# A change to a kernel

A Trainium2 kernel in raw Bass. Each change is traced through the code before it is run; then its result is given, and at the end why.

## The inputs

From the reference program:

~~~python
kernel_name = 'mk_decoder_postln_d1_seqx_r8_e9cbe8'
~~~

The reference program's inputs, by name, type and shape:

~~~text
x: float32 [8, 128, 128]
ctx_1024: float32 [8, 128, 128]
L0_attn_qkv_w: float32 [384, 128]
L0_attn_qkv_b: float32 [384]
L0_attn_proj_w: float32 [128, 128]
L0_attn_proj_b: float32 [128]
L0_attn_rel_emb: float32 [16, 199, 8]
L0_xattn_wq: float32 [128, 128]
L0_xattn_wk: float32 [128, 128]
L0_xattn_wv: float32 [128, 128]
L0_xattn_wo: float32 [128, 128]
L0_ffn_router_w: float32 [64, 128]
L0_ffn_correction_bias: float32 [64]
L0_ffn_up_w: float32 [64, 128, 64]
L0_ffn_down_w: float32 [64, 64, 128]
L0_ffn_shared_up_w: float32 [128, 256]
L0_ffn_shared_down_w: float32 [256, 128]
~~~

## The kernel

This version passes the check below. Parts that the changes do not touch are left out, as marked.

~~~python
from contextlib import ExitStack
import concourse.bass as bass
from concourse import mybir
F32 = mybir.dt.float32
BF16 = mybir.dt.bfloat16
F16 = mybir.dt.float16
F32R = mybir.dt.float32r
ALU = mybir.AluOpType
ACT = mybir.ActivationFunctionType
AX = mybir.AxisListType
NB, L, D = 8, 128, 128
H, HD = 16, 8
NG, GH = 4, 4
MAX_REL = 100
NREL = 2 * MAX_REL - 1
REL0 = L - MAX_REL
NEG = 1.0e8
# ... lines 18 to 30 stand in the diff
NU = NB * NG
STAGES = 2 * NU
LT = 2
LV = LT + 1
# ... lines 35 to 53 stand in the diff
         + [f"bias{n}" for n in range(L // 4)]
         + ["kc0", "kc1"])
def by_vector(task):
    if task.startswith("bias"):
        i = 4 * int(task[4:])
        return i < REL0 or i >= MAX_REL
    return task in ("w_self", "rel", "v0", "v1")
def out_count(task, vector):
    return sum(by_vector(t) == vector for t in TASKS[:TASKS.index(task) + 1])
# ... lines 63 to 68 stand in the diff
    v = probs_by_vector(U)
    return v, sum(probs_by_vector(n) == v for n in range(U + 1))
def decoder_layer(nc, x, ctx_in, qkv_w, qkv_b, proj_w, proj_b, rel_emb, wq, wk, wv, wo,
                  router_w, corr, up_w, down_w, sh_up, sh_down, out):
    with ExitStack() as ctx:
        def sb(name, shape, dt=F32):
            return ctx.enter_context(nc.sbuf_tensor(name, shape, dt))
        def sem(name):
            return ctx.enter_context(nc.semaphore(name))
        ps = [ctx.enter_context(nc.psum_tensor(f"bank{n}", [128, 512], F32)) for n in range(8)]
        with ExitStack() as first:
            def sb1(name, shape, dt=F32):
                return first.enter_context(nc.sbuf_tensor(name, shape, dt))
# ... lines 82 to 88 left out
        w_hi = sb("w_hi", [128, 2, E * IM], F32R)
        w_lo = sb("w_lo", [128, 2, E * IM], F32R)
        x2_hi = sb("x2_hi", [128, NB * L], F32R)
        x2_lo = sb("x2_lo", [128, NB * L], F32R)
        sh_hi = sb("sh_hi", [128, 2, NSH * 128], F32R)
        sh_lo = sb("sh_lo", [128, 2, NSH * 128], F32R)
        with ExitStack() as second:
            def sb2(name, shape, dt=F32):
                return second.enter_context(nc.sbuf_tensor(name, shape, dt))
            k_bd = sb2("k_bd", [128, 2, 2, GH, L], F32R)
# ... lines 99 to 118 stand in the diff
        rel_raw = sb("rel_raw", [128, 2, D])
        qkvb_col = sb("qkvb_col", [128, 3])
        kb_col = sb("kb_col", [128, 1])
        vb_row = sb("vb_row", [128, D])
        pb_row = sb("pb_row", [128, D])
        corr_row = sb("corr_row", [128, E])
        shared = sb("shared", [128, 2, NSH * 128])
        w_t = sb("w_t", [128, 4, D])
        wc_t = sb("wc_t", [128, 4, D])
        rw_t = sb("rw_t", [128, E])
        rel_t = sb("rel_t", [128, 2 * L])
        x_t = sb("x_t", [128, NB * L])
        q_t = sb("q_t", [128, NB * L])
        kc_t = sb("kc_t", [128, NB * L])
        v_aug = sb("v_aug", [128, 2, NB, H, NV])
# ... lines 134 to 141 stand in the diff
        o_norm = sb("o_norm", [128, 2, D])
        on_t = sb("on_t", [128, 2, D])
        res = sb("res", [128, 2, D])
# ... lines 145 to 152 left out
        r_exp = sb("r_exp", [128, HB, E])
        r_one = sb("r_one", [128, HB, E])
        score = sb("score", [128, HB, E])
        biased = sb("biased", [128, HB, E])
# ... lines 157 to 162 left out
        masked = sb("masked", [128, HB, E])
        etop = sb("etop", [128, HB, 8])
        erep = sb("erep", [128, HB, E])
        chosen = sb("chosen", [128, HB, E])
        weight = sb("weight", [128, HB, E])
        wsum = sb("wsum", [128, HB])
# ... lines 169 to 177 stand in the diff
        y_mom = sb("y_mom", [128, HB, 2])
        y_ln = sb("y_ln", [128, HB])
        y_rstd = sb("y_rstd", [128, HB])
# ... lines 181 to 186 left out
        consts_made = sem("consts_made")
        pads_made = sem("pads_made")
# ... lines 189 to 193 left out
        lo_ready = sem("lo_ready")
# ... lines 195 to 198 left out
        pv_done = sem("pv_done")
        back_ready = sem("back_ready")
        ont_ready = sem("ont_ready")
        proj_ready = sem("proj_ready")
        xt_ready = sem("xt_ready")
        q_ready = sem("q_ready")
# ... lines 205 to 211 stand in the diff
        heads_split = sem("heads_split")
        qc_split = sem("qc_split")
        bank_zero = sem("bank_zero")
# ... lines 215 to 219 left out
        pt_out_v = sem("pt_out_v")
        on_ready = sem("on_ready")
        mom_ready = sem("mom_ready")
# ... lines 223 to 229 stand in the diff
        ymom_ready = sem("ymom_ready")
        y_done = sem("y_done")
        out_a = sem("out_a")
# ... lines 233 to 236 left out
        ont_out = sem("ont_out")
        rstd_ready = sem("rstd_ready")
        xt_out = sem("xt_out")
# ... lines 240 to 247 stand in the diff
        block = ctx.enter_context(nc.Block())
        def bank_of(task):
            return ps[PREP_BANKS[TASKS.index(task) % len(PREP_BANKS)]]
        def wait_split(eng, n):
            eng.wait_ge(w_split_v, min(n + 1, BY_POOL))
            if n >= BY_POOL:
                eng.wait_ge(w_split_p, n + 1 - BY_POOL)
        @block.sync
        def _(sp):
            sp.dma_start(w_raw[:, 0:3, :], qkv_w.rearrange("(c r) d -> r c d", r=128)).then_inc(ld["w"], 16)
            sp.dma_start(w_raw[:, 3, :], proj_w).then_inc(ld["w2"], 16)
            for f in range(2):
                sp.dma_start(x_tok[:, f * HB:(f + 1) * HB, :],
                             x[f * HB:(f + 1) * HB].rearrange("b i d -> i b d")).then_inc(ld[f"x{f}"], 16)
            sp.dma_start(qkvb_col[:, :], qkv_b.rearrange("(c r) -> r c", r=128),
                         allow_slow_non_contiguous=True).then_inc(ld["qkvb"], 16)
            rel_v = rel_emb.rearrange("h m d -> m h d")
            sp.dma_start(rel_raw[:, 0, :].rearrange("m (h d) -> m h d", h=H), rel_v[0:128]).then_inc(ld["rel"], 16)
            sp.dma_start(rel_raw[0:NREL - 128, 1, :].rearrange("m (h d) -> m h d", h=H),
                         rel_v[128:NREL]).then_inc(ld["rel2"], 16)
            sp.dma_start(ctx_tok[:, :, :], ctx_in.rearrange("b i d -> i b d")).then_inc(ld["ctx"], 16)
            sp.dma_start(vb_row[:, :], qkv_b[2 * D:3 * D].partition_broadcast(128)).then_inc(ld["vb"], 16)
            for n, w in enumerate((wq, wk, wv, wo)):
                sp.dma_start(wc_raw[:, n, :], w).then_inc(ld[f"c{n}"], 16)
            sp.dma_start(pb_row[:, :], proj_b.partition_broadcast(128)).then_inc(ld["pb"], 16)
            sp.dma_start(rw_raw[:, :], router_w).then_inc(ld["rw"], 16)
            sp.dma_start(corr_row[:, :], corr.partition_broadcast(128)).then_inc(ld["corr"], 16)
            sp.dma_start(shared[:, 0, :], sh_up).then_inc(ld["sup"], 16)
            sp.dma_start(shared[:, 1, :].rearrange("p (c d) -> p c d", c=NSH),
                         sh_down.rearrange("(c i) d -> i c d", c=NSH)).then_inc(ld["sdn"], 16)
            for n in range(NB):
                if n == 0:
                    sp.wait_ge(task_done, TASKS.index(f"bias{L // 4 - 1}") + 1)
                if n >= 2:
                    wait_split(sp, n - 2)
                way, cols = piece(n)
                if way == 0:
                    sp.dma_start(incoming[:, n % 2, :].rearrange("p (e i) -> p e i", i=IM),
                                 up_w[cols.start // IM:cols.stop // IM].rearrange("e d i -> d e i"))\
                        .then_inc(ld[f"piece{n % 2}"], 16)
                else:
                    sp.dma_start(incoming[:, n % 2, :].rearrange("p (c d) -> p c d", d=D),
# ... lines 290 to 295 stand in the diff
            sp.wait_ge(stored, 32)
        @block.gpsimd
        def _(pool):
            chain = [0]
            def link(ins):
                chain[0] += 1
                ins.then_inc(pool_chain, 1)
                pool.wait_ge(pool_chain, chain[0])
            link(nc.gpsimd.memset(ident[:, :], 0.0))
            nc.gpsimd.affine_select(out=ident[:, :], in_=ident[:, :], compare_op=ALU.not_equal, fill=1.0,
# ... lines 306 to 312 stand in the diff
            nc.gpsimd.affine_select(out=head_mask[:, :], in_=head_mask[:, :], compare_op=ALU.is_ge, fill=0.0,
                                    base=HD - 1, pattern=[[HD, H]], channel_multiplier=-1).then_inc(masks_made, 1)
            nc.gpsimd.memset(rel_t[:, :], 0.0).then_inc(pads_made, 1)
            nc.gpsimd.memset(v_aug[:, :, :, :, HD:NV], 1.0).then_inc(pads_made, 1)
            link(nc.gpsimd.memset(rel_mask[:, :], 0.0))
            link(nc.gpsimd.affine_select(out=rel_mask[:, :], in_=rel_mask[:, :], compare_op=ALU.is_ge, fill=-NEG,
                                         base=MAX_REL - 1, pattern=[[1, L]], channel_multiplier=-1))
            nc.gpsimd.affine_select(out=rel_mask[:, :], in_=rel_mask[:, :], compare_op=ALU.is_ge, fill=-NEG,
                                    base=MAX_REL - 1, pattern=[[-1, L]], channel_multiplier=1).then_inc(masks_made, 1)
            link(nc.gpsimd.memset(causal[:, :], 0.0))
            nc.gpsimd.affine_select(out=causal[:, :], in_=causal[:, :], compare_op=ALU.is_ge, fill=CAUSAL,
                                    base=0, pattern=[[-1, L]], channel_multiplier=1).then_inc(consts_made, 1)
            nc.gpsimd.memset(eps_col[:, :], EPS).then_inc(consts_made, 1)
            nc.gpsimd.memset(gscore[:, :, 8:16], -3.0e38).then_inc(consts_made, 1)
            nc.gpsimd.memset(glist[:, :, TOPG:8], -3.0e38).then_inc(consts_made, 1)
# ... lines 328 to 330 left out
            pool.wait_ge(task_done, TASKS.index("x1") + 1)
            nc.gpsimd.tensor_tensor(x_tok[:, :, :], x_tok[:, :, :],
                                    pb_row[:, :].unsqueeze(1).broadcast_to([128, NB, D]), ALU.add).then_inc(xb_made, 1)
            for B in range(2 * NB):
                b, r = B % NB, B % 2
                cols = slice(b * L, (b + 1) * L)
                if B >= 2:
                    pool.wait_ge(scores_ready, 4 * (B - 1))
                if B == 0:
                    pool.wait_ge(groups_made, 2)
                    pool.wait_ge(task_done, TASKS.index(f"bias{L * 3 // 16 - 1}") + 1)
                if B in (0, NB):
                    pool.wait_ge(heads_split, 2 if B == 0 else 3)
                for part, keys in enumerate((k_hi if B < NB else kc_hi, k_t if B < NB else kc_t)):
                    nc.gpsimd.tensor_tensor(k_bd[:, part, r], keys[:, cols].unsqueeze(1).broadcast_to([128, GH, L]),
                                            slot_mask[:, :].unsqueeze(2).broadcast_to([128, GH, L]),
                                            ALU.mult).then_inc(qk_ready, 1)
                if B >= NB:
                    pool.wait_ge(qc_split, b + 1)
                for part, queries in enumerate((q_hi, q_t)):
                    nc.gpsimd.tensor_tensor(q_bd[:, part, r], queries[:, cols].unsqueeze(1).broadcast_to([128, NG, L]),
                                            group_mask[:, :].unsqueeze(2).broadcast_to([128, NG, L]),
                                            ALU.mult).then_inc(qk_ready, 1)
                if B >= NB:
# ... lines 355 to 359 left out
                    way, cols = piece(b)
                    pool.wait_ge(ld[f"piece{b % 2}"], 16 * (b // 2 + 1))
                    nc.gpsimd.tensor_copy(w_hi[:, way, cols], incoming[:, b % 2]).then_inc(w_high, 1)
                    if b >= BY_POOL:
# ... lines 364 to 378 stand in the diff
                        cols = slice(b * L, (b + 1) * L)
                        pool.wait_ge(xt_out, NB + b + 1)
                        nc.gpsimd.tensor_tensor(x2_lo[:, cols], x2_t[:, cols], x2_hi[:, cols],
                                                ALU.subtract).then_inc(x2_split, 1)
                if k >= 0:
                    pool.wait_ge(hi_ready, k + 1)
                    if k >= R:
                        pool.wait_ge(down_done, k - R + 1)
                    nc.gpsimd.tensor_tensor(unit_lo[:, k % R], unit[:, k % 3], unit_hi[:, k % R],
                                            ALU.subtract).then_inc(lo_ready, 1)
        @block.tensor
        def _(pe):
            def start(task):
                n = TASKS.index(task)
# ... lines 393 to 396 left out
            def transposes(task, blocks, rows=128):
                start(task)
                for n, src in enumerate(blocks):
                    cols = src.shape[0]
# ... lines 401 to 460 left out
            pe.wait_ge(consts_made, 1)
            pe.wait_ge(pads_made, 4)
            def product(bank, w, act, first, last):
                for n, (a, b) in enumerate(((0, 0), (1, 0), (0, 1))):
                    ins = nc.tensor.matmul(bank, w[a], act[b], start=(first and n == 0), stop=(last and n == 2),
                                           skip_group_check=True)
                return ins
# ... lines 468 to 488 left out
            def wait_probs(U):
                v, n = probs_copied(U)
                pe.wait_ge(pt_out_v if v else pt_out_a, n)
            def transpose_probs(U):
# ... lines 493 to 495 left out
                for h4 in range(GH):
                    last = nc.tensor.transpose(ps[BP][:, h4 * L:(h4 + 1) * L],
                                               probs[:, U % 3, h4 * L:(h4 + 1) * L], ident[:, :])
                last.then_inc(probst_ready, 1)
            def values_of(U):
                B, g = U // NG, U % NG
# ... lines 502 to 504 left out
                for h4 in range(GH):
                    last = nc.tensor.matmul(ps[BO][32 * h4:32 * h4 + NV, g * L:(g + 1) * L],
                                            v_aug[:, B // NB, B % NB, g * GH + h4, :],
                                            probs_t[:, U % 3, h4 * L:(h4 + 1) * L], start=True, stop=True)
                last.then_inc(pv_done, 1)
            def back(B):
# ... lines 511 to 513 left out
                for g in range(NG):
                    last = nc.tensor.transpose(ps[BM][:, g * 128:(g + 1) * 128], o_t[:, B % 2, g * 128:(g + 1) * 128],
                                               ident[:, :])
                last.then_inc(back_ready, 1)
            def turn_outputs(B):
# ... lines 519 to 525 stand in the diff
                pe.wait_ge(qc_out, B + 1) if B < NB else pe.wait_ge(logit_exp, B - NB + 1)
            def output_projection(B):
                pe.wait_ge(ont_out, B + 1)
# ... lines 529 to 533 left out
                nc.tensor.matmul(ps[BX][:, 0:D], on_t[:, B % 2, :], w, start=True, stop=True)\
                    .then_inc(proj_ready, 1)
            def turn_tokens(B):
# ... lines 537 to 543 stand in the diff
                b = B % NB
                pe.wait_ge(xt_out, B + 1)
                pe.wait_ge(mom_ready, min(B + 2, 2 * NB))
                if B == 2 * NB - 1:
                    read_tokens(B - 1)
                if B < NB:
                    nc.tensor.matmul(ps[BX][:, 0:L], wc_t[:, 0, :], x1_t[:, b % 2, :], start=True, stop=True)\
                        .then_inc(q_ready, 1)
                else:
# ... lines 553 to 593 stand in the diff
                if k == 0:
                    pe.wait_ge(ot_out, 2 * NB)
                if k == CH:
                    pe.wait_ge(ct_out, 2)
                if c >= 0:
                    w = [t[:, 1, c * 128:(c + 1) * 128] for t in (w_hi, w_lo)]
                else:
                    w = [t[:, 1, (c + NSH) * 128:(c + NSH + 1) * 128] for t in (sh_hi, sh_lo)]
                product(ps[(BO, BN)[f]][:, :], w, (unit_hi[:, k % R], unit_lo[:, k % R]), c == -NSH,
                        c == NPAIR - 1).then_inc(down_done, 1)
            def turn_y(f):
# ... lines 605 to 609 left out
                for n in range(HB):
                    last = nc.tensor.transpose(ps[BM][:, n * D:(n + 1) * D], y_t[:, n * L:(n + 1) * L], ident[:, :])
                last.then_inc(yback_ready, 1)
            for s in range(STEPS):
                k = s - MOE0
                if s < STAGES:
                    scores(s)
                if 0 <= k < 2 * CH:
# ... lines 618 to 625 stand in the diff
                        part((s - m) // NG)
                if 0 <= s - LT < STAGES:
                    transpose_probs(s - LT)
                if 0 <= s - LV < STAGES:
                    values_of(s - LV)
                if k == CH + LD + 2:
# ... lines 632 to 636 left out
        def _(act):
            chain = [0]
            def link(ins):
                chain[0] += 1
                ins.then_inc(a_chain, 1)
                act.wait_ge(a_chain, chain[0])
            act.preload_act_table_set("natural_log_exp_and_others")
            def done(task):
                act.wait_ge(task_done, TASKS.index(task) + 1)
                return bank_of(task)[:, :]
            nc.scalar.copy(x_t[:, 0:HT], done("x0")).then_inc(out_a, 1)
            nc.scalar.copy(x_t[:, HT:], done("x1")).then_inc(out_a, 1)
            act.wait_ge(ld["qkvb"], 16)
            nc.scalar.activation(q_t[:, 0:HT], done("q0"), ACT.Identity, bias=qkvb_col[:, 0:1]).then_inc(out_a, 1)
            nc.scalar.activation(q_t[:, HT:], done("q1"), ACT.Identity, bias=qkvb_col[:, 0:1]).then_inc(out_a, 1)
            link(nc.scalar.mul(kb_col[:, :], qkvb_col[:, 1:2], SCALE))
            for f in range(2):
                nc.scalar.activation(k_t[:, f * HT:(f + 1) * HT], done(f"k{f}"), ACT.Identity, bias=kb_col[:, :],
                                     scale=SCALE).then_inc(out_a, 1)
            nc.scalar.copy(wc_t[:, :, :].rearrange("p c d -> p (c d)"), done("w_cross")).then_inc(out_a, 1)
            nc.scalar.copy(ctx_t[:, 0:HT], done("ctx0")).then_inc(out_a, 1)
            nc.scalar.copy(ctx_t[:, HT:], done("ctx1")).then_inc(out_a, 1)
# ... lines 659 to 661 left out
            nc.scalar.copy(rw_t[:, :], done("w_router")[:, 0:E]).then_inc(out_a, 1)
            for n in range(L // 4):
                if not by_vector(f"bias{n}"):
                    nc.scalar.copy(pos[:, :, 4 * n:4 * n + 4],
                                   done(f"bias{n}").rearrange("p (i r) -> p r i", i=4)).then_inc(out_a, 1)
            nc.scalar.mul(kc_t[:, 0:HT], done("kc0"), SCALE).then_inc(out_a, 1)
            nc.scalar.mul(kc_t[:, HT:], done("kc1"), SCALE).then_inc(out_a, 1)
            act.wait_ge(consts_made, 4)
            def exps(U):
# ... lines 671 to 673 left out
                for h4 in range(GH):
                    last = nc.scalar.activation(probs[:, U % 3, h4 * L:(h4 + 1) * L],
                                                ps[BS[U % 3]][:, h4 * L:(h4 + 1) * L], ACT.Exp,
                                                bias=neg_max[:, U % 4, h4:h4 + 1])
                last.then_inc(exp_done, 1)
            def probs_out(U):
                act.wait_ge(probst_ready, U + 1)
                if U >= 3:
                    act.wait_ge(pv_done, U - 2)
                nc.scalar.copy(probs_t[:, U % 3, :], ps[BP][:, :]).then_inc(pt_out_a, 1)
            def outputs_out(B):
                act.wait_ge(pv_done, NG * (B + 1))
                if B >= 2:
                    act.wait_ge(back_ready, B - 1)
                nc.scalar.copy(o_t[:, B % 2, :], ps[BO][:, :]).then_inc(ot_out, 1)
            def turned_out(B):
# ... lines 690 to 692 left out
                nc.scalar.copy(on_t[:, B % 2, :], ps[BN][:, 0:128]).then_inc(ont_out, 1)
            def deviation(B):
                act.wait_ge(mom_ready, B + 1)
                link(nc.scalar.activation(ln_var[:, B % 2], moments[:, B % 2, 1:2], ACT.Ln, bias=eps_col[:, :]))
                nc.scalar.activation(rstd[:, B % 2], ln_var[:, B % 2], ACT.Exp, scale=-0.5).then_inc(rstd_ready, 1)
            def tokens_out(B):
# ... lines 699 to 705 left out
                if B >= NB:
                    nc.scalar.copy(x2_hi[:, b * L:(b + 1) * L], ps[BN][:, 0:D])
                nc.scalar.copy(dst, ps[BN][:, 0:D]).then_inc(xt_out, 1)
            def queries_out(B):
                b = B % NB
                if B < NB:
                    act.wait_ge(q_ready, b + 1)
                    act.wait_ge(qk_ready, 4 * (b + 1))
                    nc.scalar.activation(q_hi[:, b * L:(b + 1) * L].bitcast(F32R), ps[BX][:, 0:L], ACT.Identity)
                    nc.scalar.copy(qc_t[:, b * L:(b + 1) * L], ps[BX][:, 0:L]).then_inc(qc_out, 1)
                else:
                    act.wait_ge(logit_ready, b + 1)
                    if b in (HB, HB + 2):
                        act.wait_ge(exp_read, (b - HB) // 2 + 1)
                    nc.scalar.activation(r_exp[:, b % HB, :], ps[BX][:, 0:E], ACT.Exp, scale=-1.0)\
# ... lines 721 to 738 stand in the diff
                    act.wait_ge(yback_ready, 1)
                nc.scalar.copy(y_t[:, :], ps[(BO, BN)[f]][:, :]).then_inc(y_out_t, 1)
            def y_deviation(f):
                act.wait_ge(ymom_ready, f + 1)
                link(nc.scalar.activation(y_ln[:, :], y_mom[:, :, 1], ACT.Ln, bias=eps_col[:, :]))
                nc.scalar.activation(y_rstd[:, :], y_ln[:, :], ACT.Exp, scale=-0.5).then_inc(yrstd_ready, 1)
            for s in range(STEPS):
                k = s - MOE0
                for m, part in ((M - 1, outputs_out), (M + TURN + 1, turned_out), (M + TOKENS + 1, tokens_out),
# ... lines 748 to 753 stand in the diff
                    probs_out(s - LT)
                if s < STAGES:
                    exps(s)
                if 0 <= k < 2 * CH:
                    squares(k)
                if (s - M - PROJ - 1) % NG == 0 and 0 <= (s - M - PROJ - 1) // NG < 2 * NB:
                    deviation((s - M - PROJ - 1) // NG)
                if k == CH + LD:
                    y_copy(0)
                if k == CH + LD + 5:
# ... lines 764 to 767 left out
        def _(dve):
            chain = [0]
            def link(ins):
                chain[0] += 1
                ins.then_inc(v_chain, 1)
                dve.wait_ge(v_chain, chain[0])
            def mark(ins):
                chain[0] += 1
                ins.then_inc(v_chain, 1)
# ... lines 777 to 779 left out
            def done(task):
                dve.wait_ge(task_done, TASKS.index(task) + 1)
                return bank_of(task)[:, :]
            nc.vector.memset(ps[BO][:, :], 0.0).then_inc(bank_zero, 1)
            dve.wait_ge(masks_made, 1)
            nc.vector.tensor_reduce(slot_mask[:, :], head_mask[:, :].rearrange("p (g h) -> p h g", g=NG),
                                    AX.X, ALU.add).then_inc(groups_made, 1)
            nc.vector.tensor_reduce(group_mask[:, :], head_mask[:, :].rearrange("p (g h) -> p g h", g=NG),
                                    AX.X, ALU.add).then_inc(groups_made, 1)
            nc.vector.tensor_copy(w_t[:, :, :].rearrange("p c d -> p (c d)"), done("w_self")).then_inc(out_v, 1)
            dve.wait_ge(pads_made, 3)
            nc.vector.tensor_copy(rel_t[:, REL0:REL0 + NREL], done("rel")[:, 0:NREL]).then_inc(out_v, 1)
            def spread_queries(c):
                if c >= 2:
                    dve.wait_ge(task_done, TASKS.index(f"bias{8 * (c - 1) - 1}") + 1)
# ... lines 795 to 802 left out
            def values_out(half):
                nc.vector.tensor_tensor(v_aug[:, 0, half * HB:(half + 1) * HB, :, 0:HD],
                                        done(f"v{half}").rearrange("p (b h d) -> p b h d", b=HB, h=H),
                                        vb_row[:, :].rearrange("p (h d) -> p h d", h=H).unsqueeze(1)
                                        .broadcast_to([128, HB, H, HD]), ALU.add).then_inc(out_v, 1)
            def bias_out(n):
                nc.vector.tensor_tensor(pos[:, :, 4 * n:4 * n + 4], done(f"bias{n}").rearrange("p (i r) -> p r i", i=4),
                                        rel_mask[:, 4 * n:4 * n + 4].unsqueeze(1).broadcast_to([128, H * NB, 4]),
                                        ALU.add).then_inc(out_v, 1)
# ... lines 812 to 818 left out
            for n in range(L // 4):
# ... lines 820 to 823 left out
                if n == 10:
                    dve.wait_ge(out_a, out_count("k1", False))
                    split_heads(k_hi, k_t, slice(0, NB * L)).then_inc(heads_split, 1)
                if n == 17:
                    dve.wait_ge(spread_ready, 4)
                    split_heads(q_hi, q_t, slice(0, NB * L)).then_inc(heads_split, 1)
# ... lines 830 to 837 left out
            def probs_out(U):
                dve.wait_ge(probst_ready, U + 1)
                if U >= 3:
                    dve.wait_ge(pv_done, U - 2)
                nc.vector.tensor_copy(probs_t[:, U % 3, :], ps[BP][:, :]).then_inc(pt_out_v, 1)
# ... lines 843 to 851 left out
            def residual(B):
# ... lines 853 to 855 left out
                base = (x_tok if B < NB else x1_tok)[:, B % NB, :]
# ... lines 857 to 859 left out
            def layer_norm(B):
                dve.wait_ge(rstd_ready, B + 1)
                dst = (x1_tok if B < NB else x2_tok)[:, B % NB, :]
                nc.vector.tensor_scalar(dst, res[:, B % 2, :], moments[:, B % 2, 0:1], rstd[:, B % 2, :],
                                        ALU.subtract, ALU.mult).then_inc(x_norm, 1)
            def route(q, part):
                seqs = BATCHES[q][0]
                size, first = len(seqs), seqs[0] % HB
                all_n = slice(first, first + size)
                settle()
                if part == 0:
                    dve.wait_ge(logit_exp, seqs[-1] + 1)
# ... lines 872 to 897 left out
                if part == 8:
                    link(nc.vector.tensor_tensor(gkeep[:, all_n, :], grep[:, all_n, 0:EG],
                                                 gscore[:, all_n, 0:EG], ALU.not_equal))
                    mark(nc.vector.tensor_tensor(
                        masked[:, all_n, :].rearrange("p n (g e) -> p (n g) e", g=EG),
                        biased[:, all_n, :].rearrange("p n (g e) -> p (n g) e", g=EG),
                        gkeep[:, all_n, :].rearrange("p n g -> p (n g)").unsqueeze(2)
                        .broadcast_to([128, size * EG, ES]),
                        ALU.mult))
                if part == 9:
                    for n in range(first, first + size):
                        last = nc.vector.max(etop[:, n, :], masked[:, n, :])
                    mark(last)
                if part == 10:
                    for n in range(first, first + size):
                        last = nc.vector.match_replace(erep[:, n, :], etop[:, n, :], masked[:, n, :], 3.0e38)
                    link(last)
                    mark(nc.vector.tensor_tensor(chosen[:, all_n, :], erep[:, all_n, :], masked[:, all_n, :],
                                                 ALU.not_equal))
                if part == 11:
                    link(nc.vector.tensor_tensor(weight[:, all_n, :], score[:, all_n, :], chosen[:, all_n, :],
                                                 ALU.mult))
                    link(nc.vector.tensor_reduce(wsum[:, all_n], weight[:, all_n, :], AX.X, ALU.add))
                    link(nc.vector.tensor_scalar(wsum1[:, all_n], wsum[:, all_n], 1e-20, None, ALU.add))
# ... lines 922 to 938 stand in the diff
                    dve.wait_ge(shared_high, 1)
                    nc.vector.tensor_tensor(sh_lo[:, :, :], shared[:, :, :], sh_hi[:, :, :], ALU.subtract)
                way, cols = piece(n)
                nc.vector.tensor_tensor(w_lo[:, way, cols], incoming[:, n % 2], w_hi[:, way, cols],
# ... lines 943 to 963 stand in the diff
                        last = nc.vector.bn_stats(y_stats[:, n, :], y_res[:, n, :])
                    link(last)
                    for n in range(HB):
# ... lines 967 to 972 left out
                link(nc.vector.tensor_tensor(y_res[:, :, :].rearrange("p n d -> p (n d)"), ps[BM][:, :],
                                             x2_tok[:, f * HB:(f + 1) * HB, :].rearrange("p n d -> p (n d)"), ALU.add))
            def y_norm(f):
                dve.wait_ge(yrstd_ready, f + 1)
                for n in range(HB):
                    last = nc.vector.tensor_scalar(y_out[:, f * HB + n, :], y_res[:, n, :], y_mom[:, n, 0:1],
                                                   y_rstd[:, n:n + 1], ALU.subtract, ALU.mult)
                last.then_inc(y_done, 1)
            for s in range(STEPS):
                k = s - MOE0
                for m, part in ((M + BACK + 1, normalise), (M + PROJ + 1, residual), (M + NORM, layer_norm)):
                    if (s - m) % NG == 0 and 0 <= (s - m) // NG < 2 * NB:
                        part((s - m) // NG)
                if s < STAGES:
                    maxima(s)
                if 0 <= s - LT < STAGES and probs_by_vector(s - LT):
# ... lines 989 to 997 stand in the diff
                if (s - M - USE - 3) % NG == 0 and 0 <= (s - M - USE - 3) // NG < NB:
                    b = (s - M - USE - 3) // NG
                    dve.wait_ge(qc_out, b + 1)
                    nc.vector.tensor_tensor(q_t[:, b * L:(b + 1) * L], q_t[:, b * L:(b + 1) * L],
                                            q_hi[:, b * L:(b + 1) * L], ALU.subtract).then_inc(qc_split, 1)
                if (s - NG * NB - 2) % NG == 0 and 0 <= (s - NG * NB - 2) // NG < BY_POOL:
                    split_weights((s - NG * NB - 2) // NG)
                if k == CH + LD + 3:
                    y_residual(0, 0)
                if k == CH + LD + 4:
# ... lines 1008 to 1015 stand in the diff
_INS = ["x", "ctx_1024", "L0_attn_qkv_w", "L0_attn_qkv_b", "L0_attn_proj_w", "L0_attn_proj_b", "L0_attn_rel_emb",
        "L0_xattn_wq", "L0_xattn_wk", "L0_xattn_wv", "L0_xattn_wo", "L0_ffn_router_w", "L0_ffn_correction_bias",
        "L0_ffn_up_w", "L0_ffn_down_w", "L0_ffn_shared_up_w", "L0_ffn_shared_down_w"]
def kernel(**inputs):
# ... lines 1020 to 1025 left out
    for name in _INS:
        a = _np.ascontiguousarray(inputs[name])
        arrays[f"in_{name}"] = a
        args.append(nc.dram_tensor(f"in_{name}", a.shape, _mybir.dt.from_np(a.dtype), kind="ExternalInput").ap())
    args.append(nc.dram_tensor("out_0", (NB, L, D), F32, kind="ExternalOutput").ap())
# ... lines 1031 to 1033 left out
~~~

## The check

Each version is built for the chip and then run in the instruction-level simulator with its race detector on. The run must end, and the outputs must be finite and agree with the reference within bounds. A version can fail by a data race, a semaphore race, a deadlock, NaN or inf, wrong values, a read of memory that it has not written, or a refusal by the build. The simulator fills memory that was never written with NaN and refuses most reads of bytes that still belong to an earlier tile.

## Change 1, to the kernel above

~~~diff
--- before.py
+++ after.py
@@ -18,13 +18,13 @@
 CAUSAL = -1.0e30
 SCALE = float(HD) ** -0.5
 EPS = 1e-5
+TINY = 1e-18
 E, TOPK, EG, TOPG = 64, 8, 8, 4
 ES = E // EG
 IM = 64
 NPAIR = E // 2
 NSH = 2
 ROUTE_SCALE = 2.5
-LO = 4096.0
 HB = 4
 HT = HB * L
 NV = HD + 1
@@ -35,19 +35,24 @@
 M = LV + NG + 1
 MOE0 = STAGES + LV
 CH = NPAIR + NSH
+ROOTS, ROOT_RING = 2, 5
+ROOT_SETS = NPAIR // ROOTS
 LD = 4
 STEPS = MOE0 + 2 * CH + LD
 R = LD + 1
 PARTS = 14
 BACK, TURN, PROJ, TOKENS, USE = 0, 2, 4, 8, 10
 NORM = 7
-BATCHES = [(range(0, 2), 2), (range(2, 4), 3.5), (range(4, 8), 0.875)]
+BATCHES = [(range(0, 2), 2), (range(2, 4), 3.5), (range(4, 8), 1.2)]
 ROUTE0 = [NG * (NB + seqs[-1]) + M + USE + 2 for seqs, _ in BATCHES]
-CT = [ROUTE0[1] + 5, ROUTE0[2] + 17]
+def part_step(q, part):
+    return ROUTE0[q] + int(min(part, PARTS - 2) / BATCHES[q][1]) + (part == PARTS - 1)
+ROOTS_AT = [part_step(q, PARTS - 1) for q in range(len(BATCHES))]
+CT = [ROOTS_AT[1], ROOTS_AT[2] + 1]
 BY_POOL = 6
 REST2 = 2 * NB
 BS, BX, BP, BO, BM, BN = (1, 4, 0), 2, 3, 5, 6, 7
-BH, BC = (0, 1), (3, 4)
+BH = (0, 1, 3, 4)
 PREP_BANKS = [0, 1, 2, 3, 4, 6, 7]
 TASKS = (["w_self", "x0", "x1", "q0", "q1", "rel", "k0", "k1", "v0", "v1", "w_cross", "ctx0", "ctx1",
           "vc0", "vc1", "w_router"]
@@ -63,6 +68,9 @@
 def piece(n):
     size = 2 * E * IM // NB
     return n // (NB // 2), slice(n % (NB // 2) * size, (n % (NB // 2) + 1) * size)
+def units_before(sets):
+    f, m = sets // ROOT_SETS, sets % ROOT_SETS
+    return f * CH + (NSH + m * ROOTS if m else 0)
 def probs_by_vector(U):
     return U % (2 if U < NU else 4) == 0
 def probs_copied(U):
@@ -99,20 +107,20 @@
             q_bd = sb2("q_bd", [128, 2, 2, NG, L], F32R)
             kc_hi = sb2("kc_hi", [128, NB * L])
             incoming = sb2("incoming", [128, 2, 2 * E * IM // NB])
-        relu_sb = sb("relu_sb", [128, HT])
-        sq = sb("sq", [128, 2, HT])
+            probs = sb2("probs", [128, 3, 512])
+            probs_t = sb2("probs_t", [128, 3, 512])
+        roots = sb("roots", [128, ROOT_RING, ROOTS, HT])
+        scaled = sb("scaled", [128, 3, HT])
         unit = sb("unit", [128, 3, HT])
         unit_hi = sb("unit_hi", [128, R, HT], F32R)
         unit_lo = sb("unit_lo", [128, R, HT], F32R)
         ident = sb("ident", [128, 128])
         identb = sb("identb", [128, 128], BF16)
-        ident_h = sb("ident_h", [128, 128], F16)
         head_mask = sb("head_mask", [128, H])
         slot_mask = sb("slot_mask", [128, GH])
         group_mask = sb("group_mask", [128, NG])
         rel_mask = sb("rel_mask", [128, L])
         causal = sb("causal", [128, L], BF16)
-        select = sb("select", [128, NPAIR, 2, IM], F16)
         x_tok = sb("x_tok", [128, NB, D])
         ctx_tok = sb("ctx_tok", [128, NB, D])
         rw_raw = sb("rw_raw", [E, D])
@@ -134,8 +142,6 @@
         k_hi = sb("k_hi", [128, NB * L])
         q_hi = sb("q_hi", [128, NB * L])
         qc_t = q_t
-        probs = sb("probs", [128, 3, 512])
-        probs_t = sb("probs_t", [128, 3, 512])
         neg_max = sb("neg_max", [128, 4, GH])
         o_t = sb("o_t", [128, 2, 512])
         rden = sb("rden", [128, 2, H])
@@ -169,9 +175,11 @@
         wsum1 = sb("wsum1", [128, HB])
         wrec = sb("wrec", [128, HB])
         comb = sb("comb", [128, HB, E])
-        comb_rest = sb("comb_rest", [128, HB, E])
-        comb_split = sb("comb_split", [128, HB, 2, E], F16)
-        comb_t = sb("comb_t", [128, NB * L], F16)
+        comb_ln, root0, root_inv, root_sum = r_one, biased, erep, masked
+        root = sb("root", [128, HB, E])
+        root_t = sb("root_t", [E, NB * L])
+        tiny_col = sb("tiny_col", [128, 1])
+        root_dram = nc.dram_tensor("root_dram", (E, NB * L), F32, kind="Internal").ap()
         y_t = sb("y_t", [128, HT])
         y_res = sb("y_res", [128, HB, D])
         y_stats = sb("y_stats", [128, HB, 6])
@@ -205,7 +213,8 @@
         logit_ready = sem("logit_ready")
         ct_ready = sem("ct_ready")
         h_ready = sem("h_ready")
-        c_ready = sem("c_ready")
+        roots_kept = sem("roots_kept")
+        roots_here = [sem(f"roots_here{n}") for n in range(ROOT_RING)]
         down_done = sem("down_done")
         y_ready = sem("y_ready")
         yback_ready = sem("yback_ready")
@@ -223,7 +232,8 @@
         x_norm = sem("x_norm")
         exp_read = sem("exp_read")
         comb_ready = sem("comb_ready")
-        unit_ready = sem("unit_ready")
+        root_ready = sem("root_ready")
+        root_newton = sem("root_newton")
         hi_ready = sem("hi_ready")
         w_split_v = sem("w_split_v")
         x2_split = sem("x2_split")
@@ -240,8 +250,7 @@
         qc_out = sem("qc_out")
         logit_exp = sem("logit_exp")
         ct_out = sem("ct_out")
-        relu_ready = sem("relu_ready")
-        sq_ready = sem("sq_ready")
+        scaled_ready = sem("scaled_ready")
         y_out_t = sem("y_out_t")
         yrstd_ready = sem("yrstd_ready")
         stored = sem("stored")
@@ -290,6 +299,22 @@
                                  down_w.rearrange("(c e) i d -> (e i) c d", e=2)[:, cols.start // D:cols.stop // D])\
                         .then_inc(ld[f"piece{n % 2}"], 16)
             for f in range(2):
+                cols = slice(f * HT, (f + 1) * HT)
+                sp.wait_ge(ct_out, f + 1)
+                if f == 0:
+                    wait_split(sp, NB - 1)
+                    sp.wait_ge(pv_done, STAGES)
+                sp.dma_start(root_dram[:, cols], root_t[:, cols]).then_inc(roots_kept, 16)
+                sp.wait_ge(roots_kept, 16 * (f + 1))
+                for m in range(ROOT_SETS):
+                    n = f * ROOT_SETS + m
+                    if n >= ROOT_RING:
+                        sp.wait_ge(scaled_ready, units_before(n - ROOT_RING + 1))
+                    some = root_dram[2 * ROOTS * m:2 * ROOTS * (m + 1), cols].rearrange("(c e) t -> e c t", e=2)
+                    for e in range(2):
+                        sp.dma_start(roots[e * IM:(e + 1) * IM, n % ROOT_RING], some[e].partition_broadcast(IM))\
+                            .then_inc(roots_here[n % ROOT_RING], 16)
+            for f in range(2):
                 sp.wait_ge(y_done, f + 1)
                 sp.dma_start(out[f * HB:(f + 1) * HB].rearrange("b i d -> i b d"),
                              y_out[:, f * HB:(f + 1) * HB, :]).then_inc(stored, 16)
@@ -306,7 +331,7 @@
                                     base=0, pattern=[[-1, 128]], channel_multiplier=1).then_inc(ident_made, 1)
             pool.wait_ge(ident_made, 1)
             nc.gpsimd.tensor_copy(identb[:, :], ident[:, :]).then_inc(pads_made, 1)
-            nc.gpsimd.tensor_copy(ident_h[:, :], ident[:, :]).then_inc(pads_made, 1)
+            nc.gpsimd.memset(tiny_col[:, :], TINY).then_inc(pads_made, 1)
             link(nc.gpsimd.memset(head_mask[:, :], 1.0))
             link(nc.gpsimd.affine_select(out=head_mask[:, :], in_=head_mask[:, :], compare_op=ALU.is_ge, fill=0.0,
                                          base=0, pattern=[[-HD, H]], channel_multiplier=1))
@@ -364,15 +389,6 @@
                         pool.wait_ge(w_high, b + 1)
                         nc.gpsimd.tensor_tensor(w_lo[:, way, cols], incoming[:, b % 2], w_hi[:, way, cols],
                                                 ALU.subtract).then_inc(w_split_p, 1)
-                if B < NB:
-                    n = NPAIR // NB
-                    some, at = select[:, B * n:(B + 1) * n], -2 * B * n
-                    link(nc.gpsimd.memset(some, 0.0))
-                    link(nc.gpsimd.affine_select(out=some, in_=some, compare_op=ALU.not_equal, fill=1.0, base=at,
-                                                 pattern=[[-2, n], [-1, 2], [0, IM]], channel_multiplier=1))
-                    nc.gpsimd.affine_select(out=some, in_=some, compare_op=ALU.not_equal, fill=1.0 / LO,
-                                            base=at - E, pattern=[[-2, n], [-1, 2], [0, IM]],
-                                            channel_multiplier=1).then_inc(consts_made, 1)
             for k in range(-1, 2 * CH):
                 if k in (-1, REST2):
                     for b in range(0 if k < 0 else HB, HB if k < 0 else NB):
@@ -519,7 +535,7 @@
                 pe.wait_ge(on_ready, B + 1)
                 if B >= 2:
                     pe.wait_ge(xt_out, B - 1)
-                if NG * B + M + TURN > CT[0]:
+                if NG * B + M + TURN >= CT[0]:
                     pe.wait_ge(ct_out, 1)
                 nc.tensor.transpose(ps[BN][:, 0:128], o_norm[:, B % 2, :], ident[:, :]).then_inc(ont_ready, 1)
             def read_tokens(B):
@@ -537,7 +553,7 @@
                 pe.wait_ge(x_norm, B + 1)
                 src = (x1_tok if B < NB else x2_tok)[:, B % NB, :]
                 pe.wait_ge(ont_out, min(B + 2, 2 * NB))
-                if NG * B + M + TOKENS > CT[0]:
+                if NG * B + M + TOKENS >= CT[0]:
                     pe.wait_ge(ct_out, 1)
                 nc.tensor.transpose(ps[BN][:, 0:D], src, ident[:, :]).then_inc(xt_ready, 1)
             def use_tokens(B):
@@ -553,41 +569,28 @@
                     nc.tensor.matmul(ps[BX][:, 0:E], x2_t[:, b * L:(b + 1) * L], rw_t[:, :],
                                      start=True, stop=True).then_inc(logit_ready, 1)
             def turn_weights(f):
-                pe.wait_ge(comb_ready, f + 2)
-                pe.wait_ge(ont_out, min((CT[f] - M - TURN) // NG + 1, 2 * NB))
-                pe.wait_ge(xt_out, min((CT[f] - M - TOKENS) // NG + 1, 2 * NB))
+                pe.wait_ge(root_ready, f + 2)
+                pe.wait_ge(ont_out, min((CT[f] - 1 - M - TURN) // NG + 1, 2 * NB))
+                pe.wait_ge(xt_out, min((CT[f] - 1 - M - TOKENS) // NG + 1, 2 * NB))
                 for n in range(HB):
-                    last = nc.tensor.transpose(ps[BN][:, n * 64:(n + 1) * 64].bitcast(F16),
-                                               comb_split[:, n, :, :].rearrange("p s e -> p (s e)"), ident_h[:, :])
+                    last = nc.tensor.transpose(ps[BN][0:E, n * L:(n + 1) * L], root[:, n, :], ident[:, :])
                 last.then_inc(ct_ready, 1)
             def expert_up(k):
                 f, c = k // CH, k % CH - NSH
-                if k >= 2:
-                    pe.wait_ge(relu_ready, k - 1)
+                if k >= len(BH):
+                    pe.wait_ge(scaled_ready, k - len(BH) + 1)
                 if c == -NSH:
                     pe.wait_ge(x2_split, (f + 1) * HB)
                 if k == 0:
                     wait_split(pe, NB - 1)
                     pe.wait_ge(exp_done, STAGES)
+                    wait_probs(STAGES - 1)
                 if c >= 0:
                     w = [t[:, 0, c * 128:(c + 1) * 128] for t in (w_hi, w_lo)]
                 else:
                     w = [t[:, 0, (c + NSH) * 128:(c + NSH + 1) * 128] for t in (sh_hi, sh_lo)]
-                product(ps[BH[k % 2]][:, :], w, [t[:, f * HT:(f + 1) * HT] for t in (x2_hi, x2_lo)],
+                product(ps[BH[k % len(BH)]][:, :], w, [t[:, f * HT:(f + 1) * HT] for t in (x2_hi, x2_lo)],
                         True, True).then_inc(h_ready, 1)
-            def spread_weights(k):
-                f, c = k // CH, k % CH - NSH
-                if c >= 0:
-                    n = f * NPAIR + c
-                    if n >= 2:
-                        pe.wait_ge(unit_ready, k - 1 if c >= 2 else k - 1 - NSH)
-                    if c == 0:
-                        pe.wait_ge(ct_out, f + 1)
-                    if n == 0:
-                        wait_probs(STAGES - 1)
-                        pe.wait_ge(consts_made, 4 + NB)
-                    nc.tensor.matmul(ps[BC[n % 2]][:, :], select[:, c].rearrange("p e i -> p (e i)"),
-                                     comb_t[:, f * HT:(f + 1) * HT], start=True, stop=True).then_inc(c_ready, 1)
             def expert_down(k):
                 f, c = k // CH, k % CH - NSH
                 pe.wait_ge(lo_ready, k + 1)
@@ -618,8 +621,6 @@
                     expert_up(k)
                 if s in CT:
                     turn_weights(CT.index(s))
-                if 0 <= k < 2 * CH:
-                    spread_weights(k)
                 for m, part in ((M + BACK, back), (M + TURN, turn_outputs), (M + PROJ, output_projection),
                                 (M + TOKENS, turn_tokens), (M + USE, use_tokens)):
                     if (s - m) % NG == 0 and 0 <= (s - m) // NG < 2 * NB:
@@ -721,18 +722,21 @@
                         .then_inc(logit_exp, 1)
             def weights_out(f):
                 act.wait_ge(ct_ready, f + 1)
-                nc.scalar.copy(comb_t[:, f * HT:(f + 1) * HT], ps[BN][:, 0:HT // 2].bitcast(F16)).then_inc(ct_out, 1)
+                nc.scalar.copy(root_t[:, f * HT:(f + 1) * HT], ps[BN][0:E, :]).then_inc(ct_out, 1)
+            def first_roots(q):
+                seqs = BATCHES[q][0]
+                at = slice(seqs[0] % HB, seqs[0] % HB + len(seqs))
+                act.wait_ge(comb_ready, q + 1)
+                link(nc.scalar.activation(comb_ln[:, at, :], comb[:, at, :], ACT.Ln, bias=tiny_col[:, :]))
+                nc.scalar.activation(root0[:, at, :], comb_ln[:, at, :], ACT.Exp, scale=0.5).then_inc(root_newton, 1)
             def squares(k):
-                act.wait_ge(h_ready, k + 1)
-                if k == 0:
-                    wait_split(act, NB - 1)
-                else:
-                    act.wait_ge(sq_ready, k)
-                nc.scalar.activation(relu_sb[:, :], ps[BH[k % 2]][:, :], ACT.Relu).then_inc(relu_ready, 1)
-                if k >= 2:
-                    act.wait_ge(unit_ready, k - 1)
-                act.wait_ge(relu_ready, k + 1)
-                nc.scalar.activation(sq[:, k % 2], relu_sb[:, :], ACT.Square).then_inc(sq_ready, 1)
+                act.wait_ge(scaled_ready, k + 1)
+                if k >= 3:
+                    act.wait_ge(lo_ready, k - 2)
+                if k >= R:
+                    act.wait_ge(down_done, k - R + 1)
+                nc.scalar.activation(unit[:, k % 3], scaled[:, k % 3], ACT.Square)
+                nc.scalar.activation(unit_hi[:, k % R], scaled[:, k % 3], ACT.Square).then_inc(hi_ready, 1)
             def y_copy(f):
                 act.wait_ge(down_done, (f + 1) * CH)
                 if f == 1:
@@ -748,6 +752,8 @@
                                 (M + USE + 1, queries_out)):
                     if (s - m) % NG == 0 and 0 <= (s - m) // NG < 2 * NB:
                         part((s - m) // NG)
+                if s in ROOTS_AT:
+                    first_roots(ROOTS_AT.index(s))
                 if s in CT:
                     weights_out(CT.index(s))
                 if 0 <= s - LT < STAGES and not probs_by_vector(s - LT):
@@ -922,17 +928,22 @@
                     mark(nc.vector.reciprocal(wrec[:, all_n], wsum1[:, all_n]))
                 if part == 12:
                     if q >= 2:
-                        dve.wait_ge(ct_ready, 1)
+                        dve.wait_ge(root_newton, q)
                     for n in range(first, first + size):
                         last = nc.vector.tensor_scalar(comb[:, n, :], weight[:, n, :], wrec[:, n:n + 1], ROUTE_SCALE,
                                                        ALU.mult, ALU.mult)
-                    mark(last)
+                    last.then_inc(comb_ready, 1)
                 if part == 13:
-                    link(nc.vector.tensor_copy(comb_split[:, all_n, 0, :], comb[:, all_n, :]))
-                    link(nc.vector.tensor_tensor(comb_rest[:, all_n, :], comb[:, all_n, :], comb_split[:, all_n, 0, :],
-                                                 ALU.subtract))
-                    nc.vector.tensor_scalar(comb_split[:, all_n, 1, :], comb_rest[:, all_n, :], LO, None, ALU.mult)\
-                        .then_inc(comb_ready, 1)
+                    dve.wait_ge(root_newton, q + 1)
+                    link(nc.vector.reciprocal(root_inv[:, all_n, :], root0[:, all_n, :]))
+                    link(nc.vector.tensor_tensor(root_sum[:, all_n, :], comb[:, all_n, :], root_inv[:, all_n, :],
+                                                 ALU.mult))
+                    link(nc.vector.tensor_tensor(root_inv[:, all_n, :], root_sum[:, all_n, :], root0[:, all_n, :],
+                                                 ALU.add))
+                    if q >= 2:
+                        dve.wait_ge(ct_ready, 1)
+                    nc.vector.scalar_tensor_tensor(root[:, all_n, :], root_inv[:, all_n, :], 0.5, chosen[:, all_n, :],
+                                                   ALU.mult, ALU.mult).then_inc(root_ready, 1)
             def split_weights(n):
                 dve.wait_ge(w_high, n + 1)
                 if n == 0:
@@ -943,21 +954,18 @@
                                         ALU.subtract).then_inc(w_split_v, 1)
             def units(k):
                 f, c = k // CH, k % CH - NSH
-                dve.wait_ge(sq_ready, k + 1)
+                dve.wait_ge(h_ready, k + 1)
                 if k >= 3:
-                    dve.wait_ge(lo_ready, k - 2)
+                    dve.wait_ge(hi_ready, k - 2)
+                h = ps[BH[k % len(BH)]][:, :]
                 if c >= 0:
-                    n = f * NPAIR + c
-                    dve.wait_ge(c_ready, n + 1)
-                    ins = nc.vector.tensor_tensor(unit[:, k % 3], ps[BC[n % 2]][:, :], sq[:, k % 2], ALU.mult)
+                    n = f * ROOT_SETS + c // ROOTS
+                    dve.wait_ge(roots_here[n % ROOT_RING], 32 * (n // ROOT_RING + 1))
+                    ins = nc.vector.scalar_tensor_tensor(scaled[:, k % 3], h, 0.0, roots[:, n % ROOT_RING, c % ROOTS],
+                                                         ALU.max, ALU.mult)
                 else:
-                    ins = nc.vector.tensor_copy(unit[:, k % 3], sq[:, k % 2])
-                ins.then_inc(unit_ready, 1)
-            def units_high(k):
-                dve.wait_ge(unit_ready, k + 1)
-                if k >= R:
-                    dve.wait_ge(down_done, k - R + 1)
-                nc.vector.tensor_copy(unit_hi[:, k % R], unit[:, k % 3]).then_inc(hi_ready, 1)
+                    ins = nc.vector.tensor_scalar(scaled[:, k % 3], h, 0.0, None, ALU.max)
+                ins.then_inc(scaled_ready, 1)
             def y_residual(f, part):
                 if part == 1:
                     for n in range(HB):
@@ -989,9 +997,9 @@
                     probs_out(s - LT)
                 if 0 <= k < 2 * CH:
                     units(k)
-                for q, (_, rate) in enumerate(BATCHES):
+                for q in range(len(BATCHES)):
                     for part in range(PARTS):
-                        if s - ROUTE0[q] == int(part / rate):
+                        if s == part_step(q, part):
                             route(q, part)
                 if s == 2:
                     split_heads(kc_hi, kc_t, slice(0, NB * L)).then_inc(heads_split, 1)
@@ -1008,8 +1016,6 @@
                     y_residual(0, 1)
                 if k == CH + LD + 6:
                     y_norm(0)
-                if 0 <= k < 2 * CH:
-                    units_high(k)
             y_residual(1, 0)
             y_residual(1, 1)
             y_norm(1)
~~~

### Trace

**Step 1. Hunks.**
- Constants: TINY added, LO dropped, ROOTS=2, ROOT_RING=5, ROOT_SETS=16, last routing rate 1.2, new `part_step`, `ROOTS_AT`, `CT`. BH is now four banks and BC is gone.
- `units_before` added.
- Allocation: `probs`, `probs_t` move into `second`; `relu_sb`, `sq`, `ident_h`, `select` go; `roots`, `scaled` come.
- `comb_rest`, `comb_split`, `comb_t` go; four aliases, `root`, `root_t`, `tiny_col`, `root_dram` come.
- Semaphores: `c_ready`, `unit_ready`, `relu_ready`, `sq_ready` go; `roots_kept`, five `roots_here`, `root_ready`, `root_newton`, `scaled_ready` come.
- SP: store of `root_t` and broadcast loads. Pool: tiny memset; select block gone.
- PE: `>=` on CT[0], fp32 transposes of `root`, four-bank ring, `spread_weights` gone.
- ACT: `first_roots`, new `squares`. DVE: route parts 12 and 13, `units`, `units_high` gone.

**Step 2. Schedule numbers.** M=8, MOE0=67, CH=34, STEPS=139. ROUTE0 = 56, 64, 80. Part 12 falls at 62, 67, 90 (12/1.2 gives 10), part 13 at 63, 68, 91. ROOTS_AT=[63,68,91], CT=[68,92].

**Step 3. Bytes under the freed buffers.** Relative to `second`: k_bd 0-8192, q_bd to 16384, kc_hi to 20480, incoming to 28672, probs to 34816, probs_t to 40960. After release: roots 0-20480, scaled to 26624, unit to 32768, unit_hi to 43008, unit_lo to 53248. `ident`, needed from the start, begins at 53248, above 40960, so neither it nor a buffer allocated behind it sits on a transient one. The permanent region grows 20480+5124 and loses 24832, a net gain of about 0.8 KiB. The total cannot be formed from the printed lines.

**Step 4. Is the roots DMA early over k_bd, q_bd, kc_hi?** SP waits `pv_done` 64. `values_of(63)` follows `scores(63)` on PE, and matmuls complete in program order according to the Trainium skill's TensorE page, so every k_bd and q_bd read is over. Pool's kc_hi reads precede the `qk_ready` that scores need. Ordered.

**Step 5. scaled over incoming.** `units(0)` waits `h_ready` 1, and `expert_up(0)` ran `wait_split(pe, 7)`: w_split_v 6 and w_split_p 2. The ACT wait on the splits was removed, but `squares(0)` waits `scaled_ready` 1, which carries it.

**Step 6. unit and unit_hi over probs and probs_t.** Squares(0) writes probs bytes; squares(1) writes probs_t slot 0. The last transpose is covered by `wait_probs(STAGES - 1)`, moved to k==0, and `values_of(63)` at s=66 is ahead of `expert_up(0)` at s=67 on PE. `h_ready` therefore comes after the last read.

**Step 7. Banks.** Bank 0 at k=0, 1 at k=1, 3 at k=2, 4 at k=3. Banks 0, 1 and 4 were score banks, closed by `exp_done` 64; bank 3 was BP, closed by `wait_probs(63)` for the last ACT copy. For the DVE copy of U=60, PE must have waited before transposing 61; that line is left out, but nothing here changes it. At k=4, `scaled_ready` 1 means unit 0 has read bank 0. At k=67, the wait is 64, covering unit 63. Correct.

**Step 8. Rings.** scaled[k%3]: DVE waits `hi_ready` k-2, so squares(k-3) is complete, both activations. unit[k%3]: ACT waits `lo_ready` k-2. unit_hi: `down_done` k-4. `hi_ready` sits on the second Square; the first precedes it in ACT's strict FIFO, and pool's `unit_lo` reads both after it.

**Step 9. roots ring.** n=5 waits `units_before(1)`=4, so units 2 and 3, the users of set 0, are done. n=20 waits `units_before(16)`=34, all of the first half. n=31 waits `units_before(27)`=34+2+22=58: units of f=1 up to c=21, thus set 26. Slot semaphore: two DMAs of 16 each, wait 32*(use+1). The Trainium skill's DMA page warns about two in-flight DMAs sharing a semaphore; here the wait takes the full sum of both, and a later pair is issued only after DVE consumed the slot. No partial count can satisfy it.

**Step 10. DRAM round trip.** The store waits `ct_out`, reads wait `roots_kept` 16*(f+1). The f=1 store writes columns 512-1023 while f=0 reads touch 0-511: disjoint bytes. Shapes: rows 4m..4m+3 become [2,2,512], `some[e]` broadcast is [64,2,512], the same as the destination. Expert 2c lands on partitions 0-63, agreeing with the weight layout.

**Step 11. BN at CT.** At s=68 PE waits ont_out (67-10)//4+1=15 and xt_out (67-16)//4+1=13. Issued so far: turn_outputs(14) at 66, turn_tokens(12) at 64. The next users, turn_tokens(13) at 68 after the transposes and turn_outputs(15) at 70, both meet `>= CT[0]` and wait `ct_out` 1. At 92 the waits clamp to 16. `expert_down` at k==CH waits ct_out 2. Four [64,128] fp32 outputs fill exactly one bank.

**Step 12. Deadlock?** s=68: ACT first_roots(1) needs comb_ready 2 from DVE s=67. DVE: units(1), needing expert_up(1), ahead of turn_weights on PE; then route(1,13) with root_newton 2. PE then transposes, ACT copies, ct_out 1. tokens_out(13) on ACT is at 69, later. s=69: units(2) needs roots_here[0] 32, and SP depends only on events up to s=68. For f=1 ct_out 2 arrives at s=92, before units(36) at s=103, and does not need those roots. s=63 and s=91 run likewise. SP's output store comes last, and nothing waits on it. No cycle.

**Step 13. Aliases and comb.** comb_ln is r_one and root0 is biased: DVE's reads of them end before `comb_ready`, through the linked and marked parts. erep and masked are DVE's own, with the read in part 10 marked. Part 12 lost its `mark`, but part 13 waits `root_newton` q+1, which ACT raises after `comb_ready`. Batch 2 overwrites comb after root_newton 2, and root after ct_ready 1. r_one is rewritten at s=80, after part 13 of batch 1 waited for ACT.

**Step 14. tiny_col.** pads_made keeps four increments in the same order: identb, tiny, rel_t, v_aug. DVE waits 3, and comb_ready carries that to ACT. The removed consts_made 4+NB wait went with its only consumer.

**Step 15. Values.** root = 0.5*(r0 + comb/r0)*chosen, one Newton step, so ACT's Exp error becomes second order. Unchosen: Ln(1e-18) is finite, r0 about 1e-9, reciprocal 1e9, comb 0, mask 0; no inf. (max(h,0)*root)^2 equals relu(h)^2*comb. Shared units use plain relu. The F32R rounding and remainder remain consistent.

**Step 16. Legality.** scalar_tensor_tensor takes one PSUM and one SBUF tensor, within the one-PSUM-input rule. Pool touches no PSUM. The broadcast of a 2-D DRAM view is a plain source repeat, which the Trainium skill allows.

**Step 17. Weighing.** No fault was found. The riskiest new access is the roots DMA over k_bd, q_bd and kc_hi, closed by `sp.wait_ge(pv_done, STAGES)`. Remaining doubt lies in the unseen space total and the builder's handling of the new DRAM tensor. The forecast is that it passes.

Verdict before the run: it passes the check (chance of passing: 80 in 100).

### Result

The version passed the check. It also gave the right result on a Trainium2 chip.

## Why change 1 passed

A near version deadlocked:

~~~text
DeadlockException: Deadlock detected!
simulate(): machine quiescent with 26 timeline(s) still parked — deadlock:
  core 0 I-2232: parked on SemWait { wait: SyncWait { sync_type: semaphore, id: 180, ant_name: Some("xt_out"), wait_mode: sem_ge_imm, wait_value: Some(14), wait_reg: None }, receive_overhead_ns: 29 }
  core 0 I-354: parked on SemWait { wait: SyncWait { sync_type: semaphore, id: 168, ant_name: Some("hi_ready"), wait_mode: sem_ge_imm, wait_value: Some(2), wait_reg: None }, receive_overhead_ns: 35 }
[cut]
~~~

From that version to this one:

~~~diff
--- before.py
+++ after.py
@@ -536,5 +536,5 @@
                 if B >= 2:
                     pe.wait_ge(xt_out, B - 1)
-                if NG * B + M + TURN > CT[0]:
+                if NG * B + M + TURN >= CT[0]:
                     pe.wait_ge(ct_out, 1)
                 nc.tensor.transpose(ps[BN][:, 0:128], o_norm[:, B % 2, :], ident[:, :]).then_inc(ont_ready, 1)
@@ -554,5 +554,5 @@
                 src = (x1_tok if B < NB else x2_tok)[:, B % NB, :]
                 pe.wait_ge(ont_out, min(B + 2, 2 * NB))
-                if NG * B + M + TOKENS > CT[0]:
+                if NG * B + M + TOKENS >= CT[0]:
                     pe.wait_ge(ct_out, 1)
                 nc.tensor.transpose(ps[BN][:, 0:D], src, ident[:, :]).then_inc(xt_ready, 1)
@@ -571,6 +571,6 @@
             def turn_weights(f):
                 pe.wait_ge(root_ready, f + 2)
-                pe.wait_ge(ont_out, min((CT[f] - M - TURN) // NG + 1, 2 * NB))
-                pe.wait_ge(xt_out, min((CT[f] - M - TOKENS) // NG + 1, 2 * NB))
+                pe.wait_ge(ont_out, min((CT[f] - 1 - M - TURN) // NG + 1, 2 * NB))
+                pe.wait_ge(xt_out, min((CT[f] - 1 - M - TOKENS) // NG + 1, 2 * NB))
                 for n in range(HB):
                     last = nc.tensor.transpose(ps[BN][0:E, n * L:(n + 1) * L], root[:, n, :], ident[:, :])
~~~

The risk is PE order at s=68 (`CT[0]`). Within a step PE runs `turn_weights` before `turn_tokens`, and `turn_tokens(13)` falls at 4*13+8+8=68.

This version waits `xt_out` for (68-1-16)//4+1=13. The last of those is `turn_tokens(12)`, issued at s=64, so `tokens_out(12)` can supply it. The near version asked (68-16)//4+1=14, which is the printed `wait_value: Some(14)` on `xt_out`. Increment 14 comes from `tokens_out(13)` on ACT at s=69, which needs PE's `turn_tokens(13)`, queued behind that very wait. ACT itself stands earlier, likely in `weights_out(0)` on `ct_ready`, so `squares(1)` never raises `hi_ready` to 2. The parked `hi_ready` 2 is likely Pool's `pool.wait_ge(hi_ready, k + 1)` at k=1.

Transpose 13 follows `turn_weights` on PE in both versions; with the lower count it can be reached, and it overwrites columns 0-127 of `ps[BN]`. `if NG * B + M + TOKENS >= CT[0]:` is true at 68 and makes it wait `ct_out` 1, the ACT read of that bank. With `>` it would be unguarded (not run). The rule, from the code: a wait in an in-order instruction stream may count only increments whose producers do not sit behind it in that stream.

The trace in hindsight. The forecast was right. Step 11 decided it: it recounted `xt_out` as 13, placed `turn_tokens(13)` after the transposes, and had it wait `ct_out` 1. Step 12 added `tokens_out(13)` at 69.

Step 12 is false in "nothing waits on it" of the output store: `sp.wait_ge(stored, 32)` waits for both stores. That closes no cycle.

Step 17 named the roots DMA as the riskiest access; the near run broke at the step 11 wait instead.

Step 13 rested on left-out route parts and `mark`/`settle` lines for the reads of `r_one` and `biased` and the rewrite at s=80. Step 3 assumed stacked addresses. The result settles the open doubts over space and the internal DRAM tensor.

To carry over. When a block shared by several per-step tasks moves to a new step, recompute which producers on its own engine are issued before it and which after: wait only for the former, and make the latter wait for the bank's reader, checking the equal-step case.
